# A change to a kernel

A Trainium2 kernel in raw Bass. Each change is traced through the code before it is run; then its result is given, and at the end why.

## The inputs

From the reference program:

~~~python
kernel_name = 'mk_conv_seq_d2_conv_nchw64_d1e6c0'
~~~

The reference program's inputs, by name, type and shape:

~~~text
x: float32 [16, 64, 128, 128]
L0_conv_lpf: float32 [7]
L1_conv_fg_w1: float32 [16, 64]
L1_conv_fg_w2: float32 [64, 16]
L1_conv_q_w: float32 [64, 64]
L1_conv_q_b: float32 [64]
L1_conv_sr1_w: float32 [64, 64, 8, 8]
L1_conv_sr1_b: float32 [64]
L1_conv_ln1_g: float32 [64]
L1_conv_ln1_b: float32 [64]
L1_conv_kv1_w: float32 [64, 128]
L1_conv_kv1_b: float32 [128]
L1_conv_sr2_w: float32 [64, 64, 16, 16]
L1_conv_sr2_b: float32 [64]
L1_conv_ln2_g: float32 [64]
L1_conv_ln2_b: float32 [64]
L1_conv_kv2_w: float32 [64, 128]
L1_conv_kv2_b: float32 [128]
L1_conv_dw_w: float32 [64, 1, 3, 3]
L1_conv_proj_w: float32 [64, 64]
L1_conv_proj_b: float32 [64]
~~~

## The kernel

This version passes the check below. Parts that the changes do not touch are left out, as marked.

~~~python
from contextlib import ExitStack
import numpy as np
import concourse.bass as bass
from concourse import mybir
F32 = mybir.dt.float32
BF16 = mybir.dt.bfloat16
ALU = mybir.AluOpType
ACT = mybir.ActivationFunctionType
AX = mybir.AxisListType
B, C, S = 16, 64, 128
NPIX = S * S
HALF = NPIX // 2
# ... lines 13 to 15 left out
WAITS = 4
ORDER = [*range(33, 65), *range(33), *range(65, 128)]
AHEAD = 2
# ... lines 19 to 23 left out
CUTS = [HALF * i // NP for i in range(NP + 1)]
# ... lines 25 to 38 stand in the diff
    SMALL[_n] = (_off, _w)
# ... lines 40 to 55 stand in the diff
            return ctx.enter_context(nc.sbuf_tensor(name, shape, dt))
# ... lines 57 to 59 left out
        R1 = sb("R1", [128, 10240])
        R2 = sb("R2", [128, 8448])
        Z = sb("Z", [128, C, S])
        R4 = sb("R4", [128, 8448])
        W = sb("Wk", [128, 3072])
# ... lines 65 to 71 left out
        ps = ctx.enter_context(nc.psum_tensor("ps", [128, 8, 512], F32))
        def c(name, rows=128):
            o, w = SMALL[name]
            return cst[0:rows, o:o + w]
# ... lines 76 to 80 left out
        XH = [(R4, R2)[k // 4][:, o:o + 1024].rearrange("p (c w) -> p c w", c=8)
              for k, o in enumerate([0, 1024, 2048, 3072, 4352, 5376, 6400, 7424])]
        RE = R1[:, 0:C * KH].rearrange("p (c k) -> p c k", c=C)
        IM = R1[:, C * KH:2 * C * KH].rearrange("p (c k) -> p c k", c=C)
        MAG = R4[:, 0:66 * C].rearrange("p (k c) -> p k c", c=C)
        GATE = R4[:, 66 * C:132 * C].rearrange("p (k c) -> p k c", c=C)
        MAGT = R2[:, 0:33 * 128]
        HID = R2[:, 33 * 128:33 * 128 + 1152]
# ... lines 89 to 102 stand in the diff
        A1 = [W[:, 512 * i:512 * i + 512].rearrange("p (g k) -> p g k", g=4) for i in range(2)]
        A2 = [W[:, 1024 + 512 * i:1536 + 512 * i].rearrange("p (g k) -> p g k", g=4) for i in range(2)]
        RR = [W[:, 2048 + 512 * i:2560 + 512 * i] for i in range(2)]
        XS, XQ, XN, KK = (R2[0:64, 320 * i:320 * i + 320] for i in range(4))
# ... lines 107 to 124 left out
        MR = [W[0:8, 2560 + 256 * i:2816 + 256 * i].bitcast(BF16) for i in range(2)]
        OR = [W[:, 512 * i:512 * i + 512] for i in range(2)]
# ... lines 127 to 142 stand in the diff
        segs = ((0, 256, "1", VP1, 16), (256, 320, "2", VP2, 8))
# ... lines 144 to 146 left out
        mm, mids, lift, uu = st[:, 52:60], st[:, 46:48], st[:, 48:49], st[:, 10:11]
# ... lines 148 to 198 stand in the diff
            for k in range(STEPS):
# ... lines 200 to 210 left out
        def pool_median(e):
            for _ in range(8):
                yield
            for k in range(STEPS):
# ... lines 215 to 217 left out
                e.wait_ge(md_g, 2 + k)
                if k:
                    e.wait_ge(md_raise, k)
                e.tensor_scalar(lift, gg, FEWER, BIG, ALU.is_lt, ALU.mult).then_inc(md_lift, 1)
                e.wait_ge(md_lift, 2 * k + 1)
                e.tensor_tensor(lift, lift, mid, ALU.add).then_inc(md_lift, 1)
            for _ in range(8):
                yield
            for i in range(9):
                if i < 8:
                    t, xs = tmp[:, 1024 * (i % 2):1024 * (i % 2) + 1024], xc[:, 1024 * i:1024 * i + 1024]
                    e.wait_ge(md_ta, i + 1)
                    e.tensor_tensor(t, t, xs, ALU.add).then_inc(md_tb, 1)
# ... lines 231 to 235 left out
        def dve_median(e, halves):
# ... lines 237 to 292 left out
            for i in range(9):
                if i < 8:
# ... lines 295 to 297 left out
                    e.tensor_scalar(t, xs, hi, BIG, ALU.is_le, ALU.mult).then_inc(md_ta, 1)
# ... lines 299 to 307 left out
            e.tensor_copy(row[:, :], ps[0:1, 7, 384:512]).then_inc(md_g, 1)
            e.wait_ge(md_g, STEPS + 3)
# ... lines 310 to 313 left out
            e.tensor_tensor(v2, P0(1, 64), hi[0:64], ALU.subtract).then_inc(md_g, 1)
            e.tensor_scalar(gg[0:64], gg[0:64], -0.5, 0.5, ALU.mult, ALU.add).then_inc(md_got, 1)
            e.wait_ge(md_got, 2 * STEPS + 3)
            e.tensor_tensor(v2, v2, gg[0:64], ALU.mult).then_inc(md_got, 1)
            e.wait_ge(md_got, 2 * STEPS + 4)
            e.tensor_tensor(q, v2, hi[0:64], ALU.add).then_inc(md_got, 1)
            e.wait_ge(md_got, 2 * STEPS + 5)
            e.tensor_scalar(q, q, -1.0, 0.0, ALU.mult, ALU.max).then_inc(md_got, 1)
            e.wait_ge(md_got, 2 * STEPS + 6)
            e.tensor_scalar(dg, c("ident", 64)[:, 0:64], q, None, ALU.mult).then_inc(md_row, 1)
# ... lines 324 to 326 left out
        def load_next(e, it, half):
            src = (xa, xb)[half][bass.ds(it, 1), :, :, :].rearrange("a c t n -> (a t) c n")
            for t in range(2):
                e.dma_start(xc[64 * t:64 * t + 64, 4096 * half:4096 * half + 4096], src[t, :, :]).then_inc(in_xc[half], 16)
# ... lines 331 to 338 stand in the diff
            g, par, k = u // 2, u % 2, u % 3
# ... lines 340 to 349 left out
        def free_levels(e, g):
# ... lines 351 to 445 stand in the diff
                    op.then_inc(f_ps, 1)
                m = n - 1
                if m >= 0:
# ... lines 449 to 452 left out
                    if m > 1:
# ... lines 454 to 461 stand in the diff
                    e.matmul(pi[:, :, 1:64], lhsT=c("cdft"), rhs=S1[k][:, :, 65:128], start=False, stop=True).then_inc(im_ps, 1)
# ... lines 463 to 543 left out
            b6, b7 = [(xfd, 8)], [(xfa, 8)]
# ... lines 545 to 583 left out
            for half in range(2):
                for i, (s0, s1_, n, vp, w) in enumerate(segs):
                    o, _ = SMALL[f"kv{n}w"]
# ... lines 587 to 616 left out
            def scores(t, w):
                u, s4, g2 = t // 4, t % 4, w % 2
# ... lines 619 to 677 left out
            for t in range(NT + 2):
                u, s4, ahead = t // 4, t % 4, t + AHEAD
# ... lines 680 to 699 left out
        def vector(e):
            med = dve_median(e, [None, in_xc[1]])
# ... lines 702 to 737 stand in the diff
                    k = n % 2
                    e.wait_ge(f_ps, n + 1)
# ... lines 740 to 748 stand in the diff
                    e.wait_ge(im_ps, m + 1)
# ... lines 750 to 752 left out
            for grp in range(9):
# ... lines 754 to 760 stand in the diff
            for n in range(18):
                if n < 16:
                    k, s4 = n % 2, slice(4 * n, 4 * n + 4)
# ... lines 764 to 770 left out
                    e.scalar_tensor_tensor(A2[k][:, :, 0:65], IM[:, s4, :], -1.0, gt[:, s4, 0:65],
                                           ALU.mult, ALU.mult).then_inc(av, 1)
                m = n - 2
                if 0 <= m:
                    slot(1)
                    e.wait_ge(xi_ps, m + 1)
                    e.tensor_tensor(XF[:, :, 4 * m:4 * m + 4].rearrange("p w g -> p g w"),
                                    ps[:, 2 + m % 2, :].rearrange("p (g w) -> p g w", g=4), Z[:, 4 * m:4 * m + 4, :],
                                    ALU.add).then_inc(xf, 1)
# ... lines 780 to 787 left out
            def stage(g, j, bk):
# ... lines 789 to 792 left out
                e.scalar_tensor_tensor(RS[j % 2], ps[:, bk, :], c("qb"), QH[g == 2][:, o:o + 512],
                                       ALU.add, ALU.subtract).then_inc(qr, 1)
# ... lines 795 to 862 left out
            def denominators(t):
# ... lines 864 to 869 left out
                e.tensor_tensor(ON.rearrange("p (a d) -> p a d", a=16), heads[:, :, 0:16],
                                RD[t % 2].unsqueeze(2).to_broadcast([128, 16, 16]), ALU.mult).then_inc(on, 1)
            def project_out(t):
                u, s4 = t // 4, t % 4
                w0 = 2 * (16 * (u // 2) + 4 * s4) + u % 2
# ... lines 875 to 878 left out
                e.tensor_tensor(zo_, ps[:, 6, 0:256].rearrange("p (w c) -> p c w", w=4), zo_, ALU.add).then_inc(zo, 1)
# ... lines 880 to 883 left out
            for t in range(NT + 2):
                u, s4, ahead = t // 4, t % 4, t + AHEAD
# ... lines 886 to 899 left out
        def scalar(e):
            med = act_median(e)
# ... lines 902 to 939 stand in the diff
                        mg = MAG[:, 0:65, 4 * (x - 7):4 * (x + 1)]
                        e.wait_ge(mag, x + 1)
                        e.activation(mg, mg, ACT.Sqrt).then_inc(sqt, 1)
            for grp in range(9):
                if grp % 4 == 3 or grp == 8:
                    k, w = (grp // 4) % 2, 512 if grp < 8 else 128
                    rows, o = 128 if grp < 8 else 32, 512 * (grp // 4)
                    e.wait_ge(h_ps, grp // 4 + 1)
                    e.activation(HID[0:rows, o:o + w], ps[0:rows, k, 0:w], ACT.Gelu).then_inc(gelu, 1)
# ... lines 949 to 954 left out
            for n in range(18):
                m = n - 1
                if 0 <= m < 16:
# ... lines 958 to 960 left out
                    e.activation(RR[m % 2], ps[:, m % 2, :], ACT.Copy).then_inc(rr, 1)
# ... lines 962 to 965 left out
            for grp in range(1, 16, 2):
# ... lines 967 to 970 left out
                e.activation(XFT[:, 4 * grp:4 * grp + 4, :], ps[:, 4 + grp % 4, :].rearrange("p (v h) -> p v h", h=S),
                             ACT.Copy).then_inc(xfa, 1)
# ... lines 973 to 990 left out
            for h in range(4):
                e.wait_ge(kp, 8 + h)
                e.activation(KST[0:96, h, :], ps[0:96, h % 2, 0:320], ACT.Copy).then_inc(ka, 1)
            def lay_max(t):
# ... lines 995 to 998 left out
                e.activation(MR[t % 2], pb[0:8, :], ACT.Copy).then_inc(mr, 1)
            for t in range(AHEAD):
                lay_max(t)
            for t in range(NT + 2):
                u, s4 = t // 4, t % 4
                live, prev = t < NT, 0 <= t - 1 < NT
                for w in range(10):
                    if w == 8 and prev:
# ... lines 1007 to 1009 left out
                        e.activation(OR[(t - 1) % 2], ps[:, 7, :], ACT.Copy).then_inc(ou, 1)
# ... lines 1011 to 1017 left out
                    if w == 4 and t >= 2:
# ... lines 1019 to 1021 left out
                        e.activation(OX, ps[:, 6, 0:256], ACT.Copy).then_inc(ox, 1)
                    if (t, w) in STAGES:
                        stage(*STAGES[t, w])
        def gpsimd(e):
            med = pool_median(e)
# ... lines 1027 to 1051 stand in the diff
                    e.tensor_tensor(MAG[:, 0:65, 4 * m:4 * m + 4].rearrange("p k g -> p g k"), SQR[k], SQI[k],
                                    ALU.add).then_inc(mag, 1)
            for grp in range(9):
                slot(1)
            for n in range(18):
                if n < 16:
                    k, s4 = n % 2, slice(4 * n, 4 * n + 4)
# ... lines 1059 to 1064 left out
                    e.tensor_tensor(A2[k][:, :, 65:128], RE[:, s4, 1:64], gt[:, s4, 1:64], ALU.mult).then_inc(ap, 1)
# ... lines 1066 to 1082 left out
            for i, (s0, s1_, n, vp, w) in enumerate(segs):
                dst = (VS[:, 0:256] if n == "1" else VS[:, 256:320]).rearrange("p (a b) -> p a b", a=w)
                for t9 in range(9):
                    dx, dy = t9 // 3, t9 % 3
                    sc = cst[0:64, o9 + 3 * dy + dx:o9 + 3 * dy + dx + 1]
                    part = (XS, XN)[t9 % 2][:, 0:w * w].rearrange("p (a b) -> p a b", a=w) if t9 else dst
                    e.tensor_scalar(part, vp[:, dx:dx + w, dy:dy + w], sc, None, ALU.mult).then_inc(kg, 1)
                    steps += 1
                    if t9:
                        e.wait_ge(kg, steps)
                        e.tensor_tensor(dst, dst, part, ALU.add).then_inc(kg, 1)
# ... lines 1094 to 1098 left out
            for t in range(NT + 2):
                u, s4 = t // 4, t % 4
                live, prev = t < NT, 0 <= t - 1 < NT
                for w in range(10):
                    if (t, w) in STAGES:
                        stage(*STAGES[t, w])
                    if w == 9 and live and u == 7:
                        for k in (2 * s4, 2 * s4 + 1):
                            e.wait_ge(in_xh[k], 16)
                            add_median(e, k)
        def sync(e, it):
            load_next(e, it, 1)
            e.wait_ge(av, 8)
            e.wait_ge(ap, 8)
            e.dma_start(TAP1[:, :, :], sr1w).then_inc(in_w1, 16)
            e.dma_start(TAP2[:, 33:65, :], sr2w[:, 33:65, :]).then_inc(in_w2[1], 16)
            e.wait_ge(av, 16)
            e.wait_ge(ap, 16)
            e.dma_start(TAP2[:, 0:33, :], sr2w[:, 0:33, :]).then_inc(in_w2[0], 16)
            e.dma_start(TAP2[:, 65:128, :], sr2w[:, 65:128, :]).then_inc(in_w2[2], 16)
            load_unit(e, 0)
            load_unit(e, 1)
            def lay_max(t):
                u, s4 = t // 4, t % 4
# ... lines 1123 to 1125 left out
                e.dma_start(QS[u % 3][96:104, :, 512 * s4:512 * s4 + 512],
                            MR[t % 2].unsqueeze(1).to_broadcast([8, 4, 512])).then_inc(in_m[t % 2], 16)
            for t in range(AHEAD):
                lay_max(t)
            for t in range(NT):
                u, s4 = t // 4, t % 4
                if t and t + AHEAD - 1 < NT:
                    lay_max(t + AHEAD - 1)
                if u == 6:
                    if s4 == 0:
                        e.wait_ge(q_ps, 16)
                        e.wait_ge(ql, 16)
# ... lines 1138 to 1152 stand in the diff
            e.dma_start(out[bass.ds(it, 1), :, :].rearrange("a h n -> (a h) n"),
                        Z[:, :, :].rearrange("p c w -> p (c w)")).then_inc(stored, 16)
# ... lines 1155 to 1162 stand in the diff
            e.tensor_copy(selk[:, :, :, :].rearrange("p a b c -> p (a b c)"), R2[0:64, 0:1152])
# ... lines 1164 to 1166 left out
            e.tensor_copy(identb[:, :], c("ident"))
# ... lines 1168 to 1171 left out
        def first_scalar(e):
            e.wait_ge(in_xc[0], 32)
            e.wait_ge(in_xc[1], 32)
            for _ in act_median(e):
                pass
        def first_gpsimd(e):
            e.wait_ge(in_xc[0], 32)
            e.wait_ge(in_xc[1], 32)
# ... lines 1180 to 1186 stand in the diff
        def first_sync(e):
            e.dma_start(cst[:, :], small).then_inc(in_c, 16)
            e.dma_start(R2[0:64, 0:1152], lev).then_inc(in_w1, 16)
            e.dma_start(R2[96:104, 2000:3280], msel).then_inc(in_w2[0], 16)
            load_next(e, B - 2, 0)
# ... lines 1192 to 1198 stand in the diff
            e.wait_ge(in_xc[0], 32)
        cleared = range(signals[0].num, stored.num)
# ... lines 1201 to 1218 left out
def host_layout(inp):
    g = {k[8:] if k.startswith("L") else k: np.asarray(v) for k, v in inp.items()}
    sm = np.zeros((128, NSMALL), np.float32)
    def put(name, a, r0=0):
        o, w = SMALL[name]
        sm[r0:r0 + a.shape[0], o:o + a.shape[1]] = a
# ... lines 1225 to 1234 left out
    wt = np.where((n[:65] == 0) | (n[:65] == 64), 1.0, 2.0)
    put("edft", np.concatenate([np.cos(ang[0:65, :]) * wt[:, None], -2 * np.sin(ang[1:64, :])], 0) * r)
    put("swap", np.abs(n[:, None] - n[None, :]) == 64)
    put("phalf", (n[:, None] % 64 == n[None, :] % 64) * 0.5)
    lp = np.zeros(1024, np.float32)
# ... lines 1240 to 1257 stand in the diff
        w1[64 * k:64 * k + 64, 16 * k:16 * k + 16] = g["fg_w1"].T
        w2[16 * k:16 * k + 16, 64 * k:64 * k + 64] = g["fg_w2"].T
    put("w1", w1)
    put("w2", np.concatenate([w2] * 4, 0))
    qw = np.zeros((128, 128), np.float32)
# ... lines 1263 to 1270 left out
    put("qb", np.tile(g["q_b"], 2).reshape(128, 1))
# ... lines 1272 to 1278 left out
    put("pb", np.tile(g["proj_b"], (128, 1)))
    def taps(w, k):
        return np.ascontiguousarray(w.reshape(64, 64, k, k // 2, 2).transpose(4, 1, 2, 3, 0).reshape(128, k * k // 2, 64))
    lev = np.zeros((64, 3, 4, 96), np.float32)
    for h in range(4):
        for r, p in enumerate((0, 1, 2, 0, 1, 0)):
            lev[16 * h + np.arange(16), p, h, 16 * r + np.arange(16)] = 1
    msel = np.zeros((8, 4, 320), np.float32)
    for h in range(4):
        msel[2 * h:2 * h + 2, h] = -1
    halves = g["x"].reshape(B, C, 2, 2, HALF // 2)
# ... lines 1290 to 1296 stand in the diff
    nc = _bacc.Bacc("TRN2", target_bir_lowering=False, num_devices=1)
    arrays = host_layout(inputs)
    args = [nc.dram_tensor(k, a.shape, F32, kind="ExternalInput").ap() for k, a in arrays.items()]
    args.append(nc.dram_tensor("out_dram", (B, S, C * S), F32, kind="ExternalOutput").ap())
# ... lines 1301 to 1303 left out
~~~

## The check

Each version is built for the chip and then run in the instruction-level simulator with its race detector on. The run must end, and the outputs must be finite and agree with the reference within bounds. A version can fail by a data race, a semaphore race, a deadlock, NaN or inf, wrong values, a read of memory that it has not written, or a refusal by the build. The simulator fills memory that was never written with NaN and refuses most reads of bytes that still belong to an earlier tile. The race detector takes semaphore waits and drains, with what follows from them, as order. Queue order serves between TensorE's matmuls and transposes, except in the row-tile case below; on another engine it does not order a compute instruction's write after an earlier compute instruction's read, whatever the distance. It also counts as data races, when nothing orders them, two engines on one PSUM bank and 32-partition quadrant, reads included; two matmuls from different row tiles of one tiling mode into one bank and quadrant; and two Pool instructions in which different Q7 cores both read or both write the same 16 partitions, the cores being counted from each operand's start partition. A wait on an engine's compute instruction covers its earlier compute instructions. Most reads of SBUF or PSUM bytes last written under another tensor's name are refused, padding included.

## Change 1, to the kernel above

~~~diff
--- before.py
+++ after.py
@@ -25,14 +25,14 @@
 MIDS = [a + int(0.46 * (b - a)) for a, b in zip(CUTS, CUTS[1:])]
 SIGNED = sum(b - m for m, b in zip(MIDS, CUTS[1:]))
 FEWER = float(RANK - SIGNED)
-REMW = np.array([61, 62, 63, 64, 65, 66, 125, 126, 127])
-REMY = np.array([128, 129, 130, 131, 132, 256, 257, 258, 259, 260])
+P = C // 2
+MID = 5
 BIG = 1.0e30
 SMALL = {}
 _off = 0
 for _n, _w in (("ident", 128), ("pair", 128), ("ones64", 64), ("cdft", 128), ("sdft", 128), ("nsdft", 128),
                ("fdft", 128), ("edft", 128), ("swap", 128), ("phalf", 128),
-               ("ut", 266), ("dz", 128), ("d0", 64), ("d1", 64), ("ur", 80), ("w1", 32), ("w2", 128), ("qw", 128), ("qb", 1),
+               ("ut", 266), ("d0", 64), ("d1", 64), ("ur", 80), ("dbd", 96), ("dxr", 128), ("dbz", 96), ("bdm", 80), ("w1", 32), ("w2", 128), ("qw", 128), ("qb", 1),
                ("sr1b", 1), ("sr2b", 1), ("ln1g", 1), ("ln1b", 1), ("ln2g", 1), ("ln2b", 1),
                ("kv1w", 128), ("kv2w", 128), ("k1b", 1), ("v1b", 1), ("k2b", 1), ("v2b", 1),
                ("dw", 9), ("pw", 128), ("pb", 64)):
@@ -40,16 +40,16 @@
     _off += _w
 NSMALL = _off
 SIGNALS = (
-    "up_ps t1 yw_ps yr dn_ps vt tr_ps vv z_ps zz xr rup_ps t1r rup2_ps yrr "
+    "up_ps t1 tm yw_ps yr dn_ps vt tr_ps vv vr z_ps zz xr ru_ps rt rw_ps ry rd_ps rb mw_ps my mb mv_ps mq mz_ps mzz zacc0 zacc1 zacc2 zacc3 "
     "md_v md_p md_cv md_ca md_g md_lift md_raise md_ta md_tb md_got md_mm md_row md_end "
     "f_ps s1 re_ps im_ps sq im sqi mag sqt mz mt_ps mgt h_ps gelu g_ps sig "
     "av ap inv_ps rr xi_ps xf xt_ps xfd xfa "
     "q_ps qh qr qm ql c1_ps c2_ps kd ka kp kg "
     "mx_ps mx m8 lay_ps mr sc_ps ex va_ps vm vx pv_ps ou den_ps rc on ot_ps ox zb po_ps zo "
-    "in_w1 in_dr in_xc0 in_xc1 in_w20 in_w21 in_w22 in_qs0 in_qs1 in_qs2 in_m0 in_m1 "
+    "in_w1 in_xc0 in_xc1 in_w20 in_w21 in_w22 in_qs0 in_qs1 in_qs2 in_m0 in_m1 "
     "in_xh0 in_xh1 in_xh2 in_xh3 in_xh4 in_xh5 in_xh6 in_xh7 in_c stored"
 ).split()
-def program(nc, xa, xb, lev, msel, xh, small, sr1w, sr2w, restw, out, nb=B):
+def program(nc, xa, xb, lev, msel, xh, small, sr1w, sr2w, out, nb=B):
     ctx = ExitStack()
     with ctx:
         def sb(name, shape, dt=F32):
@@ -89,14 +89,19 @@
         XF = R2[:, 0:S * C].rearrange("p (w c) -> p w c", c=C)
         XFT = R4[:, 0:64 * S].rearrange("p (v h) -> p v h", h=S)
         PB = R1[:, :].rearrange("p (b k n) -> p b k n", b=2, k=10)
-        T1 = [W[:, 266 * i:266 * i + 266] for i in range(2)]
-        Y = [W[:, 532 + 532 * i:1064 + 532 * i].rearrange("p (j n) -> p j n", j=2) for i in range(2)]
-        VT = [W[:, 1596 + 266 * i:1862 + 266 * i] for i in range(2)]
-        YR = [W[0:80, 2128 + 266 * i:2394 + 266 * i] for i in range(2)]
-        T1R = W[0:72, 2660:2926]
-        dr = R4[0:80, 7296:8320].rearrange("p (k n) -> p k n", k=8)
-        XR = [W[:, 2926 + 72 * i:2998 + 72 * i].rearrange("p (g w) -> p g w", g=8) for i in range(2)]
-        V = [R4[:, 4224 + 1536 * i:5760 + 1536 * i].rearrange("p (i g n) -> p i g n", i=3, g=4) for i in range(2)]
+        T1 = [R1[:, 532 * i:532 * i + 532].rearrange("p (h c n) -> p h c n", h=2, c=2) for i in range(2)]
+        Y = [R1[:, 1064 + 1024 * i:2088 + 1024 * i].rearrange("p (j n) -> p j n", j=2) for i in range(2)]
+        VT = [R1[:, 3112 + 512 * i:3624 + 512 * i] for i in range(2)]
+        V = [R1[:, 4136 + 1024 * i:5160 + 1024 * i].rearrange("p (h g n) -> p h g n", h=2, g=4) for i in range(2)]
+        XR = R4[:, 4224:4320].rearrange("p (g w) -> p g w", w=6)
+        T1R = R4[0:96, 4320:4581]
+        YR = R4[0:80, 4581:4842]
+        RB = [R4[:, 4842 + 192 * i:5034 + 192 * i].rearrange("p (h g w) -> p h g w", h=2, w=6) for i in range(2)]
+        T1M = [R4[:, 5226 + 80 * i:5306 + 80 * i].rearrange("p (g y) -> p g y", y=MID) for i in range(2)]
+        YM = R4[:, 5386:5546].rearrange("p (j n) -> p j n", j=2)
+        BD = R4[0:80, 5546:5626].rearrange("p (g y) -> p g y", y=MID)
+        VM = R4[0:80, 5626:5754]
+        ZM = [R4[0:96, 5754 + 128 * i:5882 + 128 * i] for i in range(2)]
         S1 = [W[:, 512 * i:512 * i + 512].rearrange("p (g k) -> p g k", g=4) for i in range(2)]
         SQR = [W[:, 1024 + 260 * i:1284 + 260 * i].rearrange("p (g k) -> p g k", g=4) for i in range(2)]
         SQI = [W[:, 1544 + 260 * i:1804 + 260 * i].rearrange("p (g k) -> p g k", g=4) for i in range(2)]
@@ -127,16 +132,18 @@
         ON = W[:, 1024:1280]
         OX = W[:, 1280:1536]
         RS = [W[:, 1536 + 512 * i:2048 + 512 * i] for i in range(2)]
-        (up_ps, t1, yw_ps, yr, dn_ps, vt, tr_ps, vv, z_ps, zz, xr, rup_ps, t1r, rup2_ps, yrr,
+        (up_ps, t1, tm, yw_ps, yr, dn_ps, vt, tr_ps, vv, vr, z_ps, zz, xr, ru_ps, rt, rw_ps, ry, rd_ps, rb,
+         mw_ps, my, mb, mv_ps, mq, mz_ps, mzz, zacc0, zacc1, zacc2, zacc3,
          md_v, md_p, md_cv, md_ca, md_g, md_lift, md_raise, md_ta, md_tb, md_got, md_mm, md_row, md_end,
          f_ps, s1, re_ps, im_ps, sq, im, sqi, mag, sqt, mz, mt_ps, mgt, h_ps, gelu, g_ps, sig,
          av, ap, inv_ps, rr, xi_ps, xf, xt_ps, xfd, xfa,
          q_ps, qh, qr, qm, ql, c1_ps, c2_ps, kd, ka, kp, kg,
          mx_ps, mx, m8, lay_ps, mr, sc_ps, ex, va_ps, vm, vx, pv_ps, ou, den_ps, rc, on, ot_ps, ox, zb, po_ps, zo,
-         in_w1, in_dr, in_xc0, in_xc1, in_w20, in_w21, in_w22, in_qs0, in_qs1, in_qs2, in_m0, in_m1,
+         in_w1, in_xc0, in_xc1, in_w20, in_w21, in_w22, in_qs0, in_qs1, in_qs2, in_m0, in_m1,
          *in_xh, in_c, stored) = signals = [ctx.enter_context(nc.semaphore(n)) for n in SIGNALS]
+        zacc = [zacc0, zacc1, zacc2, zacc3]
         in_xc, in_w2, in_qs, in_m = [in_xc0, in_xc1], [in_w20, in_w21, in_w22], [in_qs0, in_qs1, in_qs2], [in_m0, in_m1]
-        ut, dz = c("ut"), c("dz")
+        ut = c("ut")
         NU = 8
         NT = 4 * NU
         o9, _ = SMALL["dw"]
@@ -148,51 +155,52 @@
         m1 = [st[:, 50:54], st[:, 54:58]]
         def P0(n, rows=128):
             return ps[0:rows, 7, 496:496 + n]
-        class MedianPe:
-            asked = 0
-        def pe_median(e, before):
+        class Bank7:
+            def __init__(self):
+                self.reader, self.asked = None, 0
+            def free(self, e):
+                if self.reader:
+                    e.wait_ge(*self.reader)
+            def ask(self):
+                self.asked += 1
+                self.reader = (md_g, self.asked)
+        def pe_median(e, b7):
             for _ in range(8):
                 yield
             e.wait_ge(md_v, 1)
-            before(e)
+            b7.free(e)
             e.matmul(P0(2), lhsT=c("swap"), rhs=pm, start=True, stop=True).then_inc(md_p, 1)
-            MedianPe.asked = 1
+            b7.ask()
             for k in range(STEPS):
                 for i in range(NP):
                     yield
                 e.wait_ge(md_cv, NP * (k + 1))
                 e.wait_ge(md_ca, NP * (k + 1))
-                e.wait_ge(md_g, MedianPe.asked)
-                before(e)
+                b7.free(e)
                 e.matmul(P0(NP), lhsT=c("pair"), rhs=cnt[:, 0:NP], start=True, stop=False)
                 e.matmul(P0(NP), lhsT=c("phalf"), rhs=cnt[:, NP:2 * NP], start=False, stop=True).then_inc(md_p, 1)
-                MedianPe.asked += 1
+                b7.ask()
             for i in range(8):
                 yield
             e.wait_ge(md_cv, NP * STEPS + 8)
-            e.wait_ge(md_g, MedianPe.asked)
-            before(e)
+            b7.free(e)
             e.matmul(P0(8), lhsT=c("pair"), rhs=cnt[:, 0:8], start=True, stop=True).then_inc(md_p, 1)
-            MedianPe.asked += 1
+            b7.ask()
             for i in range(17):
                 yield
             e.wait_ge(md_row, 1)
-            e.wait_ge(md_g, MedianPe.asked)
-            before(e)
+            b7.free(e)
             e.transpose(ps[0:1, 7, 384:512], pm[:, 0:1], c("ident")).then_inc(md_p, 1)
-            MedianPe.asked += 1
+            b7.ask()
             yield
             e.wait_ge(md_row, 2)
-            e.wait_ge(md_g, MedianPe.asked)
-            before(e)
+            b7.free(e)
             e.matmul(P0(1, 64), lhsT=row[0:1, 0:64], rhs=ones[0:1, 0:1], start=True, stop=True).then_inc(md_p, 1)
-            MedianPe.asked += 1
+            b7.ask()
             yield
             e.wait_ge(md_row, 3)
-            e.wait_ge(md_g, MedianPe.asked)
-            before(e)
+            b7.free(e)
             e.matmul(ps[:, 7, 448:512], lhsT=ones[:, :], rhs=dg, start=True, stop=True).then_inc(md_p, 1)
-            MedianPe.asked += 1
         def act_median(e):
             for _ in range(8):
                 yield
@@ -331,8 +339,6 @@
         def load_image(e, it, k):
             xr_ = xh[bass.ds(it, 1), :, :].rearrange("a h n -> (a h) n")
             e.dma_start(XH[k].rearrange("p c w -> p (c w)"), xr_[:, 1024 * k:1024 * k + 1024]).then_inc(in_xh[k], 16)
-        def load_rest(e):
-            e.dma_start(R4[0:80, 7296:8320], restw).then_inc(in_dr, 16)
         def add_median(e, k):
             e.tensor_tensor(XH[k], XH[k], sB[:, 8 * k:8 * k + 8].unsqueeze(2).to_broadcast([128, 8, 128]), ALU.add)
         def load_unit(e, u, a=0, b=24):
@@ -351,95 +357,118 @@
             for u in {1: (0, 1), 3: (2, 3)}.get(g, ()):
                 e.wait_ge(in_qs[u % 3], loaded(u))
         def tensor(e):
-            med = None
-            rests = [0, 0]
-            def bank7(e_):
-                if rests[0]:
-                    e_.wait_ge(t1r, rests[0])
-                if rests[1]:
-                    e_.wait_ge(yrr, rests[1])
-            MedianPe.asked = 0
-            med = pe_median(e, bank7)
+            b7 = Bank7()
+            med = pe_median(e, b7)
             def slot(n):
                 for _ in range(n):
                     next(med, None)
-            def rest_up(r):
-                e.wait_ge(xr, r + 1)
-                e.wait_ge(md_g, MedianPe.asked)
-                if r:
-                    e.wait_ge(yrr, r)
-                e.matmul(ps[0:72, 7, 0:266], lhsT=XR[r % 2].rearrange("p g w -> p (g w)"), rhs=ut,
-                         start=True, stop=True).then_inc(rup_ps, 1)
-                rests[0] = r + 1
-            def rest_up2(r):
-                e.wait_ge(t1r, r + 1)
-                e.matmul(ps[0:80, 7, 0:266], lhsT=c("ur", 72), rhs=T1R, start=True, stop=True).then_inc(rup2_ps, 1)
-                rests[1] = r + 1
-            for n in range(C + 6):
-                if n < C:
+            def rest_up(b):
+                e.wait_ge(xr, b + 1)
+                b7.free(e)
+                e.matmul(ps[0:96, 7, 0:261], lhsT=XR.rearrange("p g w -> p (g w)"), rhs=ut[:, 0:261],
+                         start=True, stop=True).then_inc(ru_ps, 1)
+                b7.reader = (rt, b + 1)
+            def rest_across(b):
+                b7.free(e)
+                e.wait_ge(rt, b + 1)
+                e.matmul(ps[0:80, 7, 0:261], lhsT=c("ur", 96), rhs=T1R, start=True, stop=True).then_inc(rw_ps, 1)
+                b7.reader = (ry, b + 1)
+            def rest_down(b):
+                b7.free(e)
+                e.wait_ge(ry, b + 1)
+                for h in range(2):
+                    op = e.matmul(ps[:, 7, 96 * h:96 * h + 96], lhsT=YR[:, 133 * h:133 * h + 128], rhs=c("dbd", 80),
+                                  start=True, stop=True)
+                op.then_inc(rd_ps, 1)
+                b7.reader = (rb, b + 1)
+            def mid_up(b):
+                b7.free(e)
+                e.wait_ge(tm, 8 * b + 8)
+                for j in range(2):
+                    op = e.matmul(ps[:, 7, 80 * j:80 * j + 80], lhsT=ut[:, 133 * j:133 * j + 128],
+                                  rhs=T1M[b % 2].rearrange("p g y -> p (g y)"), start=True, stop=True)
+                op.then_inc(mw_ps, 1)
+                b7.reader = (my, b + 1)
+            def mid_across(b):
+                b7.free(e)
+                e.wait_ge(my, b + 1)
+                e.wait_ge(mb, b + 1)
+                e.matmul(ps[0:80, 7, 0:128], lhsT=BD.rearrange("p g y -> p (g y)"), rhs=c("dxr", 80), start=True, stop=False)
+                for j in range(2):
+                    op = e.matmul(ps[0:80, 7, 64 * j:64 * j + 64], lhsT=YM[:, j, :], rhs=c(f"d{j}"), start=False, stop=j == 1)
+                op.then_inc(mv_ps, 1)
+                b7.reader = (mq, b + 1)
+            def mid_down(b):
+                b7.free(e)
+                e.wait_ge(mq, b + 1)
+                e.matmul(ps[0:96, 7, 0:128], lhsT=c("dbz", 80), rhs=VM, start=True, stop=True).then_inc(mz_ps, 1)
+                b7.reader = (mzz, b + 1)
+            for n in range(P + 5):
+                if n < P and n % 8 < 3:
+                    (rest_up, rest_across, rest_down)[n % 8](n // 8)
+                if n < P:
                     if n:
                         e.wait_ge(t1, n)
-                    e.matmul(ps[:, 0, 0:266], lhsT=XH[n // 8][:, n % 8, :], rhs=ut, start=True, stop=True).then_inc(up_ps, 1)
-                m = n - 4
-                if 0 <= m < C:
-                    k = m % 2
-                    e.wait_ge(vt, m + 1)
-                    if m:
-                        e.wait_ge(vv, m)
-                    for i in range(3):
-                        op = e.transpose(ps[:, 5, 128 * i:128 * i + 128], VT[k][:, (0, 128, 138)[i]:(128, 256, 266)[i]],
-                                         c("ident"))
-                    op.then_inc(tr_ps, 1)
+                    for i in range(2):
+                        x = XH[n // 4][:, 2 * (n % 4) + i, :]
+                        for j in range(2):
+                            r = slice(64 * j, 64 * j + 64)
+                            op = e.matmul(ps[:, j, 133 * i:133 * i + 133], lhsT=x[r, :], rhs=ut[r, 133 * j:133 * j + 133],
+                                          start=True, stop=True)
+                    op.then_inc(up_ps, 1)
                 m = n - 1
-                if 0 <= m < C:
-                    k = m % 2
-                    if m % 8 == 0:
-                        rest_up(m // 8)
+                if 0 <= m < P:
                     e.wait_ge(t1, m + 1)
                     if m:
                         e.wait_ge(yr, m)
                     for j in range(2):
-                        op = e.matmul(ps[:, 1 + j, 0:266], lhsT=ut[:, 128 * j:128 * j + 128], rhs=T1[k], start=True, stop=True)
+                        r = slice(64 * j, 64 * j + 64)
+                        op = e.matmul(ps[:, 2 + j, :].rearrange("p (c h n) -> p c h n", c=2, h=2),
+                                      lhsT=ut[r, 133 * j:133 * j + 128],
+                                      rhs=T1[m % 2][r].rearrange("p h c n -> p c h n")[:, :, :, 0:128], start=True, stop=True)
                     op.then_inc(yw_ps, 1)
-                    if m % 8 == 0:
-                        rest_up2(m // 8)
-                slot(1 if n >= WAITS else 0)
-                m = n - 5
-                if 0 <= m < C and m % 4 == 3:
-                    vb = (m // 4) % 2
-                    e.wait_ge(vv, m + 1)
-                    if m > 4:
-                        e.wait_ge(zz, m // 4)
-                    for j in range(4):
-                        o = slice(64 * (j % 2), 64 * (j % 2) + 64)
-                        op = e.matmul(ps[o, 6, :], lhsT=c(f"d{j}") if j < 2 else dz[:, o], rhs=V[vb][:, min(j, 2), :, :],
-                                      start=j < 2, stop=j > 1)
+                slot(1 if n > 1 else 0)
+                m = n - 2
+                if 0 <= m < P:
+                    e.wait_ge(yr, m + 1)
+                    if m:
+                        e.wait_ge(vt, m)
+                    for j in range(2):
+                        op = e.matmul(ps[64 * j:64 * j + 64, 4, :], lhsT=c(f"d{j}"), rhs=Y[m % 2][:, j, :],
+                                      start=True, stop=True)
+                    op.then_inc(dn_ps, 1)
+                m = n - 4
+                if 0 <= m < P and m % 2:
+                    gq = m // 2
+                    e.wait_ge(vr, m + 1)
+                    if gq:
+                        e.wait_ge(zz, gq)
+                    for j in range(2):
+                        op = e.matmul(ps[64 * j:64 * j + 64, 6, :], lhsT=c(f"d{j}"), rhs=V[gq % 2][:, j, :, :],
+                                      start=True, stop=True)
                     op.then_inc(z_ps, 1)
-                m = n - 2
-                if 0 <= m < C:
-                    k, r, x = m % 2, m // 8, m % 2
-                    e.wait_ge(yr, m + 1)
-                    e.wait_ge(yrr, r + 1)
-                    if m > 1:
-                        e.wait_ge(vt, m - 1)
-                    for j in range(2):
-                        o = slice(64 * j, 64 * j + 64)
-                        e.matmul(ps[o, 3 + x, 0:266], lhsT=c(f"d{j}"), rhs=Y[k][:, j, :], start=True, stop=False)
-                    for j in range(2):
-                        o = slice(64 * j, 64 * j + 64)
-                        op = e.matmul(ps[o, 3 + x, 0:266], lhsT=dr[:, m % 8, o], rhs=YR[r % 2], start=False, stop=True)
-                    op.then_inc(dn_ps, 1)
-                slot(1 if n % 6 == 0 and n >= WAITS else 0)
+                m = n - 3
+                if 0 <= m < P:
+                    e.wait_ge(vt, m + 1)
+                    if m:
+                        e.wait_ge(vv, m)
+                    for i in range(4):
+                        op = e.transpose(ps[:, 5, 128 * i:128 * i + 128], VT[m % 2][:, 128 * i:128 * i + 128], c("ident"))
+                    op.then_inc(tr_ps, 1)
+                if n >= 8 and n % 8 < 3:
+                    (mid_up, mid_across, mid_down)[n % 8](n // 8 - 1)
+                slot(1 if n > 1 else 0)
             for n in range(17):
                 slot(1)
                 if n < 16:
                     k = n % 2
                     e.wait_ge(zz, n + 1)
+                    e.wait_ge(zacc[n // 4], 96)
                     if n > 1:
                         e.wait_ge(s1, n - 1)
                     else:
-                        e.wait_ge(t1, C)
-                        e.wait_ge(yr, C)
+                        e.wait_ge(t1, P)
+                        e.wait_ge(yr, P)
                     for i in range(4):
                         op = e.matmul(ps[:, k, 128 * i:128 * i + 128], lhsT=Z[:, 4 * n + i, :], rhs=c("fdft"),
                                       start=True, stop=True)
@@ -454,8 +483,8 @@
                         e.wait_ge(sq, m - 1)
                         e.wait_ge(im, m - 1)
                     else:
-                        e.wait_ge(vt, C)
-                        e.wait_ge(vv, C)
+                        e.wait_ge(vt, P)
+                        e.wait_ge(vv, P)
                     e.matmul(pr, lhsT=c("cdft"), rhs=S1[k][:, :, 0:65], start=True, stop=False)
                     e.matmul(pr[:, :, 1:64], lhsT=c("sdft"), rhs=S1[k][:, :, 65:128], start=False, stop=True).then_inc(re_ps, 1)
                     e.matmul(pi, lhsT=c("nsdft"), rhs=S1[k][:, :, 0:65], start=True, stop=False)
@@ -702,36 +731,48 @@
             def slot(n):
                 for _ in range(n):
                     next(med, None)
-            for n in range(C + 6):
+            for n in range(P + 5):
+                if n < P and n % 8 == 0:
+                    b = n // 8
+                    e.wait_ge(ru_ps, b + 1)
+                    if b:
+                        e.wait_ge(rw_ps, b)
+                    e.tensor_copy(T1R, ps[0:96, 7, 0:261]).then_inc(rt, 1)
+                if n < P and n % 8 == 2:
+                    b = n // 8
+                    e.wait_ge(rd_ps, b + 1)
+                    if b > 1:
+                        e.wait_ge(vr, 8 * b - 8)
+                    e.tensor_copy(RB[b % 2].rearrange("p h g w -> p (h g w)"), ps[:, 7, 0:192]).then_inc(rb, 1)
+                slot(1 if n > 1 else 0)
+                m = n - 2
+                if 0 <= m < P:
+                    e.wait_ge(dn_ps, m + 1)
+                    if m > 1:
+                        e.wait_ge(tr_ps, m - 1)
+                    e.tensor_copy(VT[m % 2], ps[:, 4, :]).then_inc(vt, 1)
                 m = n - 4
-                if 0 <= m < C:
-                    vb = (m // 4) % 2
-                    e.wait_ge(tr_ps, m + 1)
-                    if m > 7 and m % 4 == 0:
-                        e.wait_ge(z_ps, m // 4 - 1)
-                    e.tensor_copy(V[vb][:, :, m % 4, :], ps[:, 5, 0:384].rearrange("p (i n) -> p i n", i=3)).then_inc(vv, 1)
-                m = n - 1
-                if 0 <= m < C and m % 8 == 0:
-                    r = m // 8
-                    e.wait_ge(rup_ps, r + 1)
-                    if r:
-                        e.wait_ge(rup2_ps, r)
-                    e.tensor_copy(T1R, ps[0:72, 7, 0:266]).then_inc(t1r, 1)
-                slot(1 if n >= WAITS else 0)
-                m = n - 5
-                if 0 <= m < C and m % 4 == 3:
-                    gq = m // 4
+                if 0 <= m < P and m % 2:
+                    gq = m // 2
                     e.wait_ge(z_ps, gq + 1)
                     if gq == 0:
                         e.wait_ge(stored, 16)
                     e.tensor_copy(Z[:, 4 * gq:4 * gq + 4, :], ps[:, 6, :].rearrange("p (g w) -> p g w", g=4)).then_inc(zz, 1)
-                m = n - 2
-                if 0 <= m < C:
-                    e.wait_ge(dn_ps, m + 1)
-                    if m > 1:
-                        e.wait_ge(tr_ps, m - 1)
-                    e.tensor_copy(VT[m % 2], ps[:, 3 + m % 2, 0:266]).then_inc(vt, 1)
-                slot(1 if n % 6 == 0 and n >= WAITS else 0)
+                m = n - 3
+                if 0 <= m < P:
+                    gq, o = m // 2, 2 * (m % 2)
+                    e.wait_ge(tr_ps, m + 1)
+                    if gq > 1:
+                        e.wait_ge(z_ps, gq - 1)
+                    e.tensor_copy(V[gq % 2][:, :, o:o + 2, :],
+                                  ps[:, 5, :].rearrange("p (c h n) -> p h c n", c=2, h=2)).then_inc(vv, 1)
+                if n >= 8 and n % 8 == 1:
+                    b = n // 8 - 1
+                    e.wait_ge(mv_ps, b + 1)
+                    if b:
+                        e.wait_ge(mz_ps, b)
+                    e.tensor_copy(VM, ps[0:80, 7, 0:128]).then_inc(mq, 1)
+                slot(1 if n > 1 else 0)
             for n in range(17):
                 slot(1)
                 if n < 16:
@@ -740,9 +781,7 @@
                     if n > 1:
                         e.wait_ge(im_ps, n - 1)
                     elif n == 0:
-                        e.wait_ge(yw_ps, C)
-                        e.wait_ge(dn_ps, C)
-                        e.wait_ge(tr_ps, C)
+                        e.wait_ge(z_ps, 16)
                     e.tensor_copy(S1[k], ps[:, k, :].rearrange("p (g k) -> p g k", g=4)).then_inc(s1, 1)
                 m = n - 1
                 if m >= 0:
@@ -754,7 +793,7 @@
                 np_ = 4 if grp < 8 else 1
                 e.wait_ge(mt_ps, grp + 1)
                 if grp == 0:
-                    e.wait_ge(xr, 8)
+                    e.wait_ge(xr, 4)
                 e.tensor_copy(MAGT[:, 512 * grp:512 * grp + 128 * np_], ps[:, 5 + grp % 2, 0:128 * np_]).then_inc(mgt, 1)
             for grp in range(9):
                 slot(1)
@@ -902,38 +941,51 @@
             def slot(n):
                 for _ in range(n):
                     next(med, None)
-            for n in range(C + 6):
-                if n < C:
+            for n in range(P + 5):
+                if n < P and n % 8 == 1:
+                    b = n // 8
+                    e.wait_ge(rw_ps, b + 1)
+                    if b:
+                        e.wait_ge(rd_ps, b)
+                        e.wait_ge(mb, b)
+                    e.activation(YR, ps[0:80, 7, 0:261], ACT.Relu, scale=4.0).then_inc(ry, 1)
+                if n < P:
                     e.wait_ge(up_ps, n + 1)
                     if n > 1:
                         e.wait_ge(yw_ps, n - 1)
-                    e.activation(T1[n % 2], ps[:, 0, 0:266], ACT.Copy).then_inc(t1, 1)
+                        e.wait_ge(tm, n - 1)
+                    e.activation(T1[n % 2].rearrange("p h c n -> p h (c n)"), ps[:, 0:2, 0:266], ACT.Copy).then_inc(t1, 1)
                 m = n - 1
-                if 0 <= m < C:
+                if 0 <= m < P:
                     e.wait_ge(yw_ps, m + 1)
                     if m > 1:
                         e.wait_ge(dn_ps, m - 1)
-                    e.activation(Y[m % 2], ps[:, 1:3, 0:266], ACT.Relu, scale=4.0).then_inc(yr, 1)
-                    if m % 8 == 0:
-                        r = m // 8
-                        e.wait_ge(rup2_ps, r + 1)
-                        if r > 1:
-                            e.wait_ge(dn_ps, 8 * r - 8)
-                        e.activation(YR[r % 2], ps[0:80, 7, 0:266], ACT.Relu, scale=4.0).then_inc(yrr, 1)
-                slot(1 if n >= WAITS else 0)
-                slot(1 if n % 6 == 0 and n >= WAITS else 0)
+                    e.activation(Y[m % 2], ps[:, 2:4, :], ACT.Relu, scale=4.0).then_inc(yr, 1)
+                slot(1 if n > 1 else 0)
+                if n >= 8 and n % 8 == 0:
+                    b = n // 8 - 1
+                    e.wait_ge(mw_ps, b + 1)
+                    if b:
+                        e.wait_ge(mv_ps, b)
+                    e.activation(YM.rearrange("p j n -> p (j n)"), ps[:, 7, 0:160], ACT.Relu, scale=4.0).then_inc(my, 1)
+                if n >= 8 and n % 8 == 2:
+                    b = n // 8 - 1
+                    e.wait_ge(mz_ps, b + 1)
+                    if b > 1:
+                        e.wait_ge(zacc[b - 2], 96)
+                    e.activation(ZM[b % 2], ps[0:96, 7, 0:128], ACT.Copy).then_inc(mzz, 1)
+                slot(1 if n > 1 else 0)
             for n in range(17):
                 slot(1)
                 m = n - 1
                 if m >= 0:
                     pr = ps[:, 2 + m % 2, 0:260].rearrange("p (g k) -> p g k", g=4)
                     e.wait_ge(re_ps, m + 1)
+                    if m == 0:
+                        e.wait_ge(tm, P)
                     e.activation(RE[:, 4 * m:4 * m + 4, :], pr, ACT.Copy)
                     if m > 1:
                         e.wait_ge(mag, m - 1)
-                    else:
-                        e.wait_ge(dn_ps, C)
-                        e.wait_ge(tr_ps, C)
                     e.activation(SQR[m % 2], pr, ACT.Square).then_inc(sq, 1)
                 for x in ([m - 1] if m < 15 else [m - 1, m]) if m > 0 else []:
                     if x % 8 == 7:
@@ -1027,25 +1079,52 @@
             def slot(n):
                 for _ in range(n):
                     next(med, None)
-            for n in range(C + 6):
-                if n % 8 == 0 and n < C:
-                    r = n // 8
-                    if r > 1:
-                        e.wait_ge(rup_ps, r - 1)
-                    for w0, w1, o in ((61, 67, 0), (125, 128, 6)):
-                        op = e.tensor_copy(XR[r % 2][:, :, o:o + w1 - w0], XH[r][:, :, w0:w1])
-                    op.then_inc(xr, 1)
-                slot(1 if n >= WAITS else 0)
-                slot(1 if n % 6 == 0 and n >= WAITS else 0)
+            def gather(b):
+                if b:
+                    e.wait_ge(ru_ps, b)
+                for i in range(2):
+                    op = e.tensor_copy(XR[:, 8 * i:8 * i + 8, :], XH[2 * b + i][:, :, 61:67])
+                op.then_inc(xr, 1)
+            gather(0)
+            for n in range(P + 5):
+                if n < P:
+                    b, o = n // 8, 2 * (n % 8)
+                    e.wait_ge(t1, n + 1)
+                    if b > 1 and o == 0:
+                        e.wait_ge(mw_ps, b - 1)
+                    e.tensor_tensor(T1M[b % 2][:, o:o + 2, :], T1[n % 2][:, 0, :, 128:133], T1[n % 2][:, 1, :, 128:133],
+                                    ALU.add).then_inc(tm, 1)
+                    if o == 14 and b < 3:
+                        gather(b + 1)
+                slot(1 if n > 1 else 0)
+                if n < P and n % 8 == 2:
+                    b = n // 8
+                    e.wait_ge(ry, b + 1)
+                    if b:
+                        e.wait_ge(mv_ps, b)
+                    e.tensor_tensor(BD, c("bdm", 80).rearrange("p (g y) -> p g y", y=MID),
+                                    YR[:, 128:133].unsqueeze(1).to_broadcast([80, 16, MID]), ALU.mult).then_inc(mb, 1)
+                m = n - 3
+                if 0 <= m < P:
+                    gq, o, b = m // 2, 2 * (m % 2), m // 8
+                    e.wait_ge(vv, m + 1)
+                    e.wait_ge(rb, b + 1)
+                    part = V[gq % 2][:, :, o:o + 2, 61:67]
+                    e.tensor_tensor(part, part, RB[b % 2][:, :, 2 * (m % 8):2 * (m % 8) + 2, :], ALU.add).then_inc(vr, 1)
+                if n >= 12 and n % 8 == 4:
+                    b = n // 8 - 1
+                    e.wait_ge(mzz, b + 1)
+                    e.wait_ge(zz, 4 * b + 4)
+                    for z in range(6):
+                        e.dma_start(Z[61 + z:62 + z, 16 * b:16 * b + 16, :], ZM[b % 2][16 * z:16 * z + 16, :],
+                                    accum_op=ALU.add).then_inc(zacc[b], 16)
+                slot(1 if n > 1 else 0)
             for n in range(17):
                 slot(1)
                 m = n - 1
                 if m >= 0:
                     k = m % 2
                     e.wait_ge(im, m + 1)
-                    if m < 2:
-                        e.wait_ge(dn_ps, C)
-                        e.wait_ge(tr_ps, C)
                     e.tensor_tensor(SQI[k], IM[:, 4 * m:4 * m + 4, :], IM[:, 4 * m:4 * m + 4, :], ALU.mult).then_inc(sqi, 1)
                     e.wait_ge(sqi, m + 1)
                     e.wait_ge(sq, m + 1)
@@ -1138,15 +1217,12 @@
                         e.wait_ge(sc_ps, 240)
                     for k in (2 * s4, 2 * s4 + 1):
                         load_image(e, it, k)
-                    if s4 == 3:
-                        load_rest(e)
                 if u == 7 and s4 == 0:
                     e.wait_ge(sc_ps, 280)
                     load_next(e, it, 0)
                 for v, t0 in LOADS.items():
                     if t0 <= t < t0 + 4:
                         load_unit(e, v, 6 * (t - t0), 6 * (t - t0) + 6)
-            e.wait_ge(in_dr, 16)
             e.wait_ge(in_xc[0], 32)
             e.wait_ge(zo, NT)
             e.sem_clear(stored)
@@ -1155,8 +1231,7 @@
         def first_tensor(e):
             e.wait_ge(in_c, 16)
             e.wait_ge(vm, 1)
-            MedianPe.asked = 0
-            for _ in pe_median(e, lambda e_: None):
+            for _ in pe_median(e, Bank7()):
                 pass
         def first_vector(e):
             e.wait_ge(in_w1, 16)
@@ -1180,7 +1255,6 @@
             for _ in pool_median(e):
                 pass
             e.wait_ge(md_end, 1)
-            e.wait_ge(in_dr, 16)
             for k in range(8):
                 e.wait_ge(in_xh[k], 16)
                 add_median(e, k)
@@ -1192,7 +1266,6 @@
             load_next(e, B - 1, 1)
             for k in range(8):
                 load_image(e, B - 1, k)
-            load_rest(e)
             e.wait_ge(md_end, 1)
             e.sem_clear(in_xc[0])
             load_next(e, B - 1, 0)
@@ -1240,18 +1313,22 @@
     lp[512:519] = g["lpf"]
     rows = np.arange(261)[:, None]
     d = lp[512 + 6 - rows + 2 * n[None, :]]
+    up = lp[512 + np.arange(261)[None, :] - 2 * n[:, None]]
     put("d0", d[0:128, 0:64])
-    put("d1", d[128:256, 64:128])
-    up = lp[512 + np.arange(261)[None, :] - 2 * n[:, None]]
-    ur = np.zeros((72, 80), np.float32)
-    dr = np.zeros((80, 8, 128), np.float32)
-    halves = (n[None, :] < 64) == (REMY[:, None] < 200)
-    for k in range(8):
-        ur[9 * k:9 * k + 9, 10 * k:10 * k + 10] = up[np.ix_(REMW, REMY)]
-        dr[10 * k:10 * k + 10, k] = np.where(halves, d[REMY], np.float32(0))
-    put("ur", ur[:, 0:80])
-    put("ut", np.concatenate([up[:, 0:256], up[:, REMY]], 1))
-    put("dz", np.where(halves, d[REMY], np.float32(0)), 118)
+    put("d1", d[133:261, 64:128])
+    put("ut", np.concatenate([up, up[:, 128:133]], 1))
+    ur, dbd = np.zeros((96, 80), np.float32), np.zeros((80, 96), np.float32)
+    dbz, bdm = np.zeros((80, 6, 16), np.float32), np.zeros((80, 80), np.float32)
+    for k in range(16):
+        ur[6 * k:6 * k + 6, 5 * k:5 * k + 5] = up[61:67, 128:133]
+        dbd[5 * k:5 * k + 5, 6 * k:6 * k + 6] = d[128:133, 61:67]
+        dbz[5 * k:5 * k + 5, :, k] = d[128:133, 61:67]
+        bdm[5 * k:5 * k + 5, 5 * k:5 * k + 5] = 1
+    put("ur", ur)
+    put("dbd", dbd)
+    put("dxr", np.concatenate([d[128:133]] * 16, 0))
+    put("dbz", dbz.reshape(80, 96))
+    put("bdm", bdm)
     w1 = np.zeros((128, 32), np.float32)
     w2 = np.zeros((32, 128), np.float32)
     for k in range(2):
@@ -1290,7 +1367,7 @@
     return {"xa_in": np.ascontiguousarray(np.roll(halves, -2, 0)[:, :, :, 0]), "xb_in": np.ascontiguousarray(np.roll(halves, -1, 0)[:, :, :, 1]), "lev_in": lev.reshape(64, 1152),
             "msel_in": msel.reshape(8, 1280),
             "xh_in": np.ascontiguousarray(np.roll(g["x"], -1, 0).transpose(0, 2, 1, 3)).reshape(B, S, C * S), "small_in": sm, "sr1_in": taps(g["sr1_w"], 8),
-            "sr2_in": taps(g["sr2_w"], 16), "rest_in": dr.reshape(80, 1024)}
+            "sr2_in": taps(g["sr2_w"], 16)}
 def kernel(**inputs):
     import concourse.bacc as _bacc
     from concourse.bass_utils import run_bass_kernel_spmd as _run
~~~

### Trace

1. Hunks in order.
 - Constants: REMW/REMY go; `P = C // 2` = 32, `MID = 5`. SMALL loses dz and gains dbd, dxr, dbz, bdm.
 - Signals: rest and mid names added, `in_dr` dropped, `restw` dropped.
 - Views: T1, Y, VT, V move to R1; XR, T1R, YR, RB, T1M, YM, BD, VM, ZM sit in R4 columns 4224 to 6010.
 - Bank7 object replaces MedianPe.
 - Tensor, vector, scalar and gpsimd first loops run `range(P + 5)`, n = 0..36, over banks 0 to 7; entry waits of the f phase change.
 - `load_rest` and its waits go; host matrices are rebuilt.

2. Spaces. R1 views end at 4136 + 2048 = 6184 of 10240. R4 views end at 5754 + 256 = 6010 of 8448, above XH[3], which ends at 4096. SMALL grows by 400 − 128 = 272 floats, 1088 bytes a partition. The other allocations are partly left out, so no total is formed.

3. Is the split arithmetic right? `up` has taps where 0 <= r − 2n <= 6, so inputs 0..63 reach outputs 0..132 and inputs 64..127 reach 128..260. `ut` columns 0:133 are outputs 0..132; columns 133:266 are outputs 133..260, then 128..132. T1M sums the two middle partials at 128:133 of each half. Outputs 128..132 need inputs 61..66, which `up[61:67, 128:133]` gives. In the down filter rows 0..127 feed n <= 63, rows 133..260 feed n >= 64, and rows 128..132 feed only 61..66. The slices d0, d1, dbd and dbz match.

4. Layouts. bank j holds columns 133*i, copied as (h, c, n): right. yw orders (c h n); bank 4 and VT keep that; four transposes give [y, (c h w)], and the copy "p (c h n) -> p h c n" fills V as h, g, w. RB is (h, g, w6), added at `61:67`. BD times dxr sums the middle columns of each g; dbz gives partitions (z, g), so `ZM[16*z:16*z+16]` is row 61+z for 16 channels. Relu falls on complete upsampled sums everywhere, T1M being summed first.

5. Row tiles. K = 64 operands at partitions 0 and 64: bank j (up) and bank 2+j (yw) each get only row tile j. No bank meets both tiles. dn and z use K = 128 with disjoint output quadrants. The increment on the last matmul covers earlier ones: the Trainium skill's TensorE page says matmuls complete in program order.

6. Reuse, first stage, trips n = 0, 9, 31. T1[n%2] waits `yw_ps, n - 1` and `tm, n - 1`, so at n = 9 the PE and Pool readers of trip 7 are done. Y waits `dn_ps, m - 1`, VT waits `tr_ps, m - 1`, bank 4 waits `vt, m`, bank 5 waits `vv, m`, bank 6 waits `zz, gq`. V waits `z_ps, gq - 1`; z had waited `vr, m + 1`, which covers the Pool add. At m = 31, gq = 15, vr reaches 32 at n = 34, and z follows at n = 35.

7. Rest and mid buffers. XR: `ru_ps, b` before each new gather. T1R: `rw_ps, b`. YR has two readers and waits both `rd_ps, b` and `mb, b`. RB slot b−2: `vr, 8 * b - 8` covers its eight adds. T1M: `mw_ps, b - 1`. YM and BD: `mv_ps, b`. VM: `mz_ps, b`. ZM: `zacc[b - 2], 96`. None is left open.

8. Bank 7 and cycles. Every rest, mid and median user calls `b7.free` before it writes, and all but the last median matmul set reader afterward. Could that cycle? At n = 8: rest_up is read by DVE before its first slot; mid_up is read by ACT before its second slot. At n = 9, YR is read before ACT's slot and VM before DVE's second slot. At n = 10, RB comes before DVE's first slot and ZM before ACT's second. A median request in PE slot s must be answered in DVE slot s, since DVE at n = 10 waits `rd_ps` ahead of its next slot. Most of dve_median is left out, so that alignment cannot be confirmed; the replaced rest_up also waited for md_g while DVE waited rup_ps ahead of its slot, so the visible structure agrees. All four engines take two slots per n from n = 2.

9. Other waits across queues. PE slot 1 at n needs t1 n and yr n−1, from ACT trip n−1. ACT's T1 waits tm n−1 from Pool trip n−2. Pool at n = 12 waits mzz 1 (n = 10) and zz 4 (n = 11); the last, n = 36, waits mzz 4 (n = 34) and zz 16 (n = 35). mid_up(3) at n = 32 needs tm 32, from n = 31. No cycle appears.

10. The accumulating DMA. It is issued from GpSimd, as the DMA page requires for accumulate. Does anything else touch those bytes meanwhile? Six DMAs hit six different partitions, after `e.wait_ge(zz, 4 * b + 4)` covers the DVE writes of channels 16b..16b+15. Readers wait for `zacc[n // 4]` >= 96 = 6 × 16, the full count, so partial increments cannot satisfy it. Destination is [1, 16, 128], source [16, 128]: equal counts in the same order. Whether the builder demands equal rank is not shown.

11. Overlays after the loop. RE covers T1, Y, VT and the first 24 columns of V; ACT waits re_ps 1 and `tm, P`, and PE had waited vr. IM overlaps V and waits im_ps. MAG covers XH[0..3], which Pool itself read in gather; the order runs xr, rest_up, re_ps, sq, then Pool's `sq` wait. GATE covers ZM; zacc was waited by PE ahead. S1, SQR and SQI are in W, which the first stage no longer uses, so the dropped dn_ps/tr_ps waits have no object.

12. Names. `b6, b7 = ...` rebinds b7 later in tensor, after the last rest or mid call; pe_median holds its own reference. Dropping `in_dr` leaves no printed wait on it. The `args` order matches the new signature. A DVE, ACT or Pool op on 80 or 96 partitions starts at 0. Pool touches no PSUM.

13. Weighing. Nothing found fails with certainty. Remaining risks are the DMA rank mismatch, the unseen median alignment and slot total (70 here against 77), and the unseen space total. The riskiest new access is the accumulate into Z, closed by `e.wait_ge(zacc[n // 4], 96)` and the zz wait. The forecast is a pass.

Verdict before the run: it passes the check (chance of passing: 77 in 100).

### Result

The version failed with a semaphore race.

~~~text
SemaphoreRace: Pool (I-10118) drains, which waits for semaphore $126 zacc0 to reach 192, the software DGE's count for the DMAs it queued on it, but the semaphore is at 96 after being decremented or cleared without a dma_reset: on hardware Pool is still waiting (dma_reset the semaphore before clearing it).
~~~

## Trying a fix

Pool's drain expects 192 on `zacc0`, but the semaphore stands at 96. One pass queues six DMAs on it, each `accum_op=ALU.add).then_inc(zacc[b], 16)` issued from Pool, so 96. `cleared = range(signals[0].num, stored.num)` takes in all four zacc semaphores; the left-out end of a pass likely clears that range. The semaphore then returns to 0, while the software DGE keeps its count of 96. The next pass raises the semaphore to 96 and the count to 192. Change 1 set this off by bringing in the only printed Pool DMAs; the sync queue's are hardware DGE. The repair can reset that count for `zacc0` to `zacc3` once their DMAs have landed and before the clear. The end of `gpsimd` serves: it is Pool's own queue and lies inside every pass, and the constant 96 waits stay right.

~~~diff
--- before.py
+++ after.py
@@ -1186,4 +1186,7 @@
                             e.wait_ge(in_xh[k], 16)
                             add_median(e, k)
+            for landed in zacc:
+                e.wait_ge(landed, 96)
+            e.dma_reset(range(zacc0.num, zacc3.num + 1))
         def sync(e, it):
             load_next(e, it, 1)
~~~

Each pass now ends on Pool with all four counts at 96 landed, then reset, so the drain no longer expects 192 and the next pass counts from zero again. The four waits add no cycle, as nothing later on Pool feeds those DMAs. The semaphores stand side by side in SIGNALS, so the range holds only them. Remaining risks are the form of argument that `dma_reset` takes, its order against the left-out clear, and a value fault hidden so far. Chance of passing: 77 in 100.

The patched version passed the check.

The run bears out that resetting the count of `zacc0` to `zacc3` at the end of `gpsimd` cures the fault, and that `dma_reset` takes the range; it was not run on a chip. The clear itself stands in left-out lines: its place was a guess, marked likely, and that the reset comes before it is inferred from the pass. No run tested the four 96 waits alone, so their need is not proven. The change is kept whole; Pool only waits at its end for DMAs whose results PE already awaited.

## Why change 1 failed

The deciding rule comes from the message: a semaphore on which the software DGE has queued DMAs, and on which it will queue more, needs a dma_reset before it is cleared, because clearing the semaphore does not clear the DGE's own count. Before the change no printed DMA was issued under `gpsimd`, so no such count arose in the printed lines and the clear between trips was harmless. The message says a chip's Pool would still be waiting, a likely hang.

The trace in hindsight. Step 10 went wrong. It checked "the full count, so partial increments cannot satisfy it" for one trip only and did not ask how `zacc` starts the next trip. Step 13 rested its forecast on that same wait and weighed no clear. Step 10 also used the accumulate rule to approve the Pool queue without noting that this brings in the first printed `e.dma_start` under `gpsimd`. Step 1 listed the signals, but no step visited `cleared = range(signals[0].num, stored.num)`. That line, with `bass.ds(it, 1)` and `nb=B`, points to `zacc` being reused after a clear, and the failing version prints no `dma_reset`.

The recounts hold: 70 slots against 77, 272 floats, 6 × 16 = 96. Step 10's rank doubt was unfounded, since the patched version keeps the same six accumulating DMAs and passed. The bank 7 alignment left open in step 8 and the space total left open in step 2 are not touched by the patch either, and both got through the check.

To carry over. When a change puts a DMA on the Pool queue inside a repeated body, check whether its completion semaphore is cleared or decremented between trips without a dma_reset, and count over two trips.
